# Vector-engine schedule across rounds: the closing solve of tile set 1, one coefficient spread and the step-counter restart moved into the next round's first search

A Trainium2 kernel in raw Bass, reviewed for correctness before it was run.

## The reference

~~~python
import numpy as np
import jax
import jax.numpy as jnp
def _softmax(x, axis=-1):
    return jax.nn.softmax(x, axis=axis)
def _gelu(x):
    return jax.nn.gelu(x, approximate=True)
def _silu(x):
    return jax.nn.silu(x)
def _sigmoid(x):
    return jax.nn.sigmoid(x)
def _layernorm(x, axis=-1, eps=1e-05):
    m = jnp.mean(x, axis=axis, keepdims=True)
    v = jnp.var(x, axis=axis, keepdims=True)
    return (x - m) / jnp.sqrt(v + eps)
def _scatter_add(tgt, idx, src, axis=0):
    return tgt.at[idx].add(src)
def _segment_sum(src, seg, n):
    return jax.ops.segment_sum(src, seg, n)
kernel_name = 'mk_conv_preact_d2_conv_nchw64_r2_66e8d2'
def setup_inputs(seed: int=0):
    np.random.seed(seed)
    _w = jnp.asarray
    def _rec_inputs():
        import jax
        import jax.numpy as jnp
        _gk = jax.random.key(seed)
        x = -0.0003929 + 0.9999 * jax.random.normal(jax.random.fold_in(_gk, 1), (16, 32, 64, 64), jnp.float32)
        return x
    x = _rec_inputs()
    def _L0_conv_setup():
        import jax, jax.numpy as jnp
        import numpy as np
        from jax import lax
        EPS = 1e-05
        def quantize_ternary(w):
            scale = jnp.maximum(jnp.mean(jnp.abs(lax.stop_gradient(w))), EPS)
            ws = w / scale
            wq = lax.stop_gradient(jnp.clip(jnp.round(ws), -1.0, 1.0) - ws) + ws
            return wq * scale
        def conv2d(x, w, b):
            out = lax.conv_general_dilated(x, w, window_strides=(1, 1), padding=[(1, 1), (1, 1)], dimension_numbers=('NCHW', 'OIHW', 'NCHW'))
            return out + b[None, :, None, None]
        key = jax.random.key(seed)
        k1, k2, k3, k4, k5 = jax.random.split(key, 5)
        N, C_in, C_out, H, W, K = (16, 32, 32, 64, 64, 3)
        fan_in = C_in * K * K
        bound = 1.0 / np.sqrt(fan_in)
        x = jax.random.normal(k1, (N, C_in, H, W), dtype=jnp.float32)
        w = jax.random.uniform(k2, (C_out, C_in, K, K), minval=-bound, maxval=bound, dtype=jnp.float32)
        b = jax.random.uniform(k3, (C_out,), minval=-bound, maxval=bound, dtype=jnp.float32)
        w_child = jax.random.uniform(k4, (C_out, C_in, K, K), minval=-bound, maxval=bound, dtype=jnp.float32) * 0.01
        b_child = jnp.zeros((C_out,), dtype=jnp.float32)
        gate = jnp.zeros((1,), dtype=jnp.float32)
        return {'x': x, 'w': w, 'b': b, 'w_child': w_child, 'b_child': b_child, 'gate': gate}
    _L0_conv_all = _L0_conv_setup()
    _L0_conv_in = {k: v for k, v in _L0_conv_all.items() if k in ('w', 'b', 'w_child', 'b_child', 'gate')}
    del _L0_conv_all
    def _L1_conv_setup():
        import jax, jax.numpy as jnp
        import numpy as np
        K_MAX = 5
        PATCH = 4
        DIAG_EPS = 1e-05
        EPS = 1e-10
        def batch_omp(X, D):
            M, B = X.shape
            N = D.shape[1]
            G = D.T @ D + DIAG_EPS * jnp.eye(N, dtype=X.dtype)
            h_bar = (D.T @ X).T
            h = h_bar
            x_stack = None
            L = jnp.ones((B, 1, 1), X.dtype)
            I = jnp.zeros((B, 0), jnp.int32)
            mask = jnp.zeros((B, N), bool)
            bidx = jnp.arange(B)
            for k in range(1, K_MAX + 1):
                scores = jnp.abs(h * (~mask).astype(h.dtype))
                index = jnp.argmax(scores, axis=1).astype(jnp.int32)
                mask = mask.at[bidx, index].set(True)
                if k > 1:
                    G_stack = G[I, index[:, None]]
                    w = jax.scipy.linalg.solve_triangular(L, G_stack[..., None], lower=True)[..., 0]
                    w_corner = jnp.sqrt(jnp.clip(1.0 - jnp.sum(w * w, axis=1, keepdims=True), DIAG_EPS))
                    top = jnp.concatenate([L, jnp.zeros((B, k - 1, 1), X.dtype)], axis=2)
                    bot = jnp.concatenate([w, w_corner], axis=1)[:, None, :]
                    L = jnp.concatenate([top, bot], axis=1)
                I = jnp.concatenate([I, index[:, None]], axis=1)
                h_stack = jnp.take_along_axis(h_bar, I, axis=1)[..., None]
                y = jax.scipy.linalg.solve_triangular(L, h_stack, lower=True)
                x_stack = jax.scipy.linalg.solve_triangular(jnp.swapaxes(L, -1, -2), y, lower=False)[..., 0]
                beta = jnp.einsum('bk,bkn->bn', x_stack, G[I])
                h = h_bar - beta
            coeffs = jnp.zeros((B, N), X.dtype).at[bidx[:, None], I].set(x_stack)
            return coeffs.T
        key = jax.random.key(seed)
        k1, k2 = jax.random.split(key)
        z = jax.random.normal(k1, (32, 32, 64, 64), dtype=jnp.float32)
        dictionary = jax.random.normal(k2, (512, 256), dtype=jnp.float32)
        return {'z': z, 'dictionary': dictionary}
    _L1_conv_all = _L1_conv_setup()
    _L1_conv_in = {k: v for k, v in _L1_conv_all.items() if k in ('dictionary',)}
    del _L1_conv_all
    return {'x': x, 'L0_conv_w': _L0_conv_in['w'], 'L0_conv_b': _L0_conv_in['b'], 'L0_conv_w_child': _L0_conv_in['w_child'], 'L0_conv_b_child': _L0_conv_in['b_child'], 'L0_conv_gate': _L0_conv_in['gate'], 'L1_conv_dictionary': _L1_conv_in['dictionary']}
def reference(x, L0_conv_w, L0_conv_b, L0_conv_w_child, L0_conv_b_child, L0_conv_gate, L1_conv_dictionary):
    import jax
    import jax.numpy as jnp
    def _L0_conv_ref(x, w, b, w_child, b_child, gate):
        import jax, jax.numpy as jnp
        import numpy as np
        from jax import lax
        EPS = 1e-05
        def quantize_ternary(w):
            scale = jnp.maximum(jnp.mean(jnp.abs(lax.stop_gradient(w))), EPS)
            ws = w / scale
            wq = lax.stop_gradient(jnp.clip(jnp.round(ws), -1.0, 1.0) - ws) + ws
            return wq * scale
        def conv2d(x, w, b):
            out = lax.conv_general_dilated(x, w, window_strides=(1, 1), padding=[(1, 1), (1, 1)], dimension_numbers=('NCHW', 'OIHW', 'NCHW'))
            return out + b[None, :, None, None]
        out = conv2d(x, quantize_ternary(w), b)
        child_out = conv2d(x, quantize_ternary(w_child), b_child)
        g = jax.nn.sigmoid(gate)
        return out + g * child_out
    def _L1_conv_ref(z, dictionary):
        import jax, jax.numpy as jnp
        import numpy as np
        K_MAX = 5
        PATCH = 4
        DIAG_EPS = 1e-05
        EPS = 1e-10
        def batch_omp(X, D):
            M, B = X.shape
            N = D.shape[1]
            G = D.T @ D + DIAG_EPS * jnp.eye(N, dtype=X.dtype)
            h_bar = (D.T @ X).T
            h = h_bar
            x_stack = None
            L = jnp.ones((B, 1, 1), X.dtype)
            I = jnp.zeros((B, 0), jnp.int32)
            mask = jnp.zeros((B, N), bool)
            bidx = jnp.arange(B)
            for k in range(1, K_MAX + 1):
                scores = jnp.abs(h * (~mask).astype(h.dtype))
                index = jnp.argmax(scores, axis=1).astype(jnp.int32)
                mask = mask.at[bidx, index].set(True)
                if k > 1:
                    G_stack = G[I, index[:, None]]
                    w = jax.scipy.linalg.solve_triangular(L, G_stack[..., None], lower=True)[..., 0]
                    w_corner = jnp.sqrt(jnp.clip(1.0 - jnp.sum(w * w, axis=1, keepdims=True), DIAG_EPS))
                    top = jnp.concatenate([L, jnp.zeros((B, k - 1, 1), X.dtype)], axis=2)
                    bot = jnp.concatenate([w, w_corner], axis=1)[:, None, :]
                    L = jnp.concatenate([top, bot], axis=1)
                I = jnp.concatenate([I, index[:, None]], axis=1)
                h_stack = jnp.take_along_axis(h_bar, I, axis=1)[..., None]
                y = jax.scipy.linalg.solve_triangular(L, h_stack, lower=True)
                x_stack = jax.scipy.linalg.solve_triangular(jnp.swapaxes(L, -1, -2), y, lower=False)[..., 0]
                beta = jnp.einsum('bk,bkn->bn', x_stack, G[I])
                h = h_bar - beta
            coeffs = jnp.zeros((B, N), X.dtype).at[bidx[:, None], I].set(x_stack)
            return coeffs.T
        D = dictionary / (jnp.linalg.norm(dictionary, axis=0, keepdims=True) + EPS)
        B, C, H, W = z.shape
        p = PATCH
        hb, wb = (H // p, W // p)
        patches = z.reshape(B, C, hb, p, wb, p).transpose(0, 2, 4, 1, 3, 5).reshape(B * hb * wb, C * p * p)
        X = patches.T
        coeffs = batch_omp(X, D)
        X_hat = D @ coeffs
        recon = X_hat.T.reshape(B, hb, wb, C, p, p).transpose(0, 3, 1, 4, 2, 5).reshape(B, C, H, W)
        return recon
    def _gn(v, G=32, eps=1e-05):
        B_, C_, H_, W_ = v.shape
        g = v.reshape(B_, G, C_ // G, H_, W_)
        m = jnp.mean(g, axis=(2, 3, 4), keepdims=True)
        s = jnp.var(g, axis=(2, 3, 4), keepdims=True)
        return ((g - m) / jnp.sqrt(s + eps)).reshape(v.shape)
    def _ln_c(v, eps=1e-06):
        m = jnp.mean(v, axis=1, keepdims=True)
        s = jnp.var(v, axis=1, keepdims=True)
        return (v - m) / jnp.sqrt(s + eps)
    def _ln_t(v, eps=1e-05):
        m = jnp.mean(v, axis=-1, keepdims=True)
        s = jnp.var(v, axis=-1, keepdims=True)
        return (v - m) / jnp.sqrt(s + eps)
    def _to_tokens(v):
        B_, C_, H_, W_ = v.shape
        return v.reshape(B_, C_, H_ * W_).transpose(0, 2, 1)
    def _from_tokens(t, like):
        B_, C_, H_, W_ = like.shape
        return t.transpose(0, 2, 1).reshape(B_, C_, H_, W_)
    x = x + _L0_conv_ref(_gn(x), L0_conv_w, L0_conv_b, L0_conv_w_child, L0_conv_b_child, L0_conv_gate)
    x = x + _L1_conv_ref(_gn(x), L1_conv_dictionary)
    return x
_drawn_inputs = setup_inputs
def setup_inputs(seed=0):
    import zlib
    import numpy as np
    out = dict(_drawn_inputs(seed))
    spreads = {'L0_conv_b_child': (0.0, 0.1)}
    factors = {'L0_conv_w_child': 3.877}
    for name, (base, spread) in spreads.items():
        noise = np.random.default_rng([zlib.crc32(name.encode()), seed]).standard_normal(out[name].shape)
        drawn = base * np.exp(spread * noise) if base else spread * noise
        out[name] = jnp.asarray(drawn.astype(out[name].dtype))
    for name, factor in factors.items():
        out[name] = (out[name] * factor).astype(out[name].dtype)
    return out
~~~

## The kernel before

This version passed the check below.

Parts that the change does not touch are left out, as marked.

~~~python
import numpy as np
import concourse.bass as bass
import concourse.mybir as mybir
from contextlib import ExitStack
F32 = mybir.dt.float32
BF16 = mybir.dt.bfloat16
U32 = mybir.dt.uint32
ALU = mybir.AluOpType
ACT = mybir.ActivationFunctionType
AX = mybir.AxisListType
def build_program(nc, x_in, w_in, b_in, wc_in, bc_in, gate_in, dict_in, out):
    IMAGES, C, H, W = x_in.shape
    P = 128
    ATOM_DIM, ATOMS = dict_in.shape
    PATCH = 4
    GR = H // PATCH
    PIX = GR * W
    PAD_W = W + 2
    STEPS = 5
    IMG_R = 4
    ROUNDS = IMAGES // IMG_R
    TILES = 4
    CHUNKS = ATOMS // P
    TAPS = 9
    HALF = PIX // 2
    GN_EPS = 1e-5
    DIAG_EPS = 1e-5
    SCALE_EPS = 1e-5
    NORM_EPS = 1e-10
    JUNK = 3
    DVE_SQUARES = (1, 3)
    KEPT = 11
    BY_DMA = IMAGES - 2
    ACT_TERMS = [(1, 1, 1, 1)] * (ROUNDS - 1) + [(2, 2, 1, 1)]
    ctx = ExitStack()
    with ctx:
        def sb(name, shape, dt=F32):
            return ctx.enter_context(nc.sbuf_tensor(name, shape, dt))
        def sem(name):
            return ctx.enter_context(nc.semaphore(name))
        gram_dram = nc.dram_tensor("gram", [ATOMS, ATOMS], F32, kind="Internal").ap()
# ... lines 42 to 97 left out
        def three_images(t):
            return t.bitcast(BF16)[:, 0:3 * (GR + 1) * W].rearrange("p (a g w) -> p a g w", a=3, w=W)
        unread = three_images(z[:, 0:2, :].rearrange("p m n -> p (m n)"))
        unread_first = three_images(diag[1][:, :, :, :].rearrange("p t j n -> p (t j n)"))
        iota_i = junk[:, 0:2, :].rearrange("p a n -> p (a n)").bitcast(U32)
        spare_z = z[:, :, :].rearrange("p m n -> p (m n)")
        def terms_of(r, m):
            if r < ROUNDS - 1:
                return coef[:, (m + 2) % IMG_R, :, :].rearrange("p (i t) n -> p i t n", i=1)
            first = 2 * ATOMS * sum(ACT_TERMS[r][:m])
            part = spare_z[:, first:first + 2 * ATOMS * ACT_TERMS[r][m]]
            return part.rearrange("p (i t n) -> p i t n", t=2, n=ATOMS)
        first = 2 * ATOMS * sum(ACT_TERMS[ROUNDS - 1])
        last_coef_t = spare_z[:, first:first + CHUNKS * 2 * P].rearrange("p (k n) -> p k n", k=CHUNKS)
        h = [ctx.enter_context(nc.psum_tensor(f"h{s}", [P, TILES, ATOMS], F32)) for s in range(2)]
        conv_ps = ctx.enter_context(nc.psum_tensor("conv_ps", [P, 2, HALF], F32))
        back_ps = [ctx.enter_context(nc.psum_tensor(f"back_ps{b}", [P, 2, 2 * P], F32)) for b in range(2)]
        def halves(t):
            return [t[:, 0:2, :], t[:, 2:4, :]]
        end_ps = [back_ps, back_ps, halves(h[0]), halves(h[1])]
        final_ps = conv_ps[:, 0, :].rearrange("p (k n) -> p k n", k=CHUNKS)
# ... lines 119 to 179 left out
        def image_parts(f, m):
            b = xb[:, m]
            inner = slice(0, (PATCH - 1) * C)
            return [part[:, :, 1:W + 1] for part in (xa[:, m, 1:GR], b[:, 0:GR - 1],
                                                     xa[inner, m, 0:1], b[inner, GR - 1:GR])]
        def hold(eng, signal, value):
            eng.wait_ge(signal, value)
        @block.sync
        def _(sp):
            def rows_of(image, q):
                return image[:, q:H:PATCH, :]
            def channels(q):
                return slice(q * C, (q + 1) * C)
            def source(n):
                return x_in[n] if isinstance(n, int) else x_in[bass.ds(n, 1)].rearrange("a c r w -> (a c) r w")
            def load_a(n, m):
                src = source(n)
                for q in range(PATCH):
                    down = q // (PATCH - 1)
                    sp.dma_start(xa[channels(q), m, down:GR + down, 1:W + 1], rows_of(src, q)).then_inc(xa_loaded[m], 16)
            def load_b(n, part, loaded):
                src = source(n)
                for q in range(PATCH):
                    up = q // (PATCH - 1)
                    sp.dma_start(part[channels(q), 0:GR - up, 1:W + 1], rows_of(src, q + 1)).then_inc(loaded, 16)
            def for_all_groups(t):
                return t.rearrange("(a o) n -> a o n", a=1).to_broadcast([PATCH, C, t.shape[1]])
            for i, w_d in enumerate([w_in, wc_in]):
                sp.dma_start(w_raw[:, i, :],
# ... lines 209 to 223 left out
            def store(r, m):
                n = IMG_R * r + m
                if n < BY_DMA:
                    sp.wait_ge(y_added[n % 2], 16 * (n // 2 + 1))
                else:
                    sp.wait_ge(image_added[n - BY_DMA], 2)
                dst = out[n] if isinstance(n, int) else out[bass.ds(n, 1)].rearrange("a c r w -> (a c) r w")
                src = x1[:, n % KEPT, :]
                for q in range(PATCH):
                    sp.dma_start(rows_of(dst, q), src[channels(q)].rearrange("p (g w) -> p g w", w=W)).then_inc(
                        place_stored[n] if n < IMAGES - KEPT else y_stored, 16)
            def body(r, front, more, behind):
                if behind:
                    store(r - 1, 0)
                if front and more:
                    loads_ahead(r + 1)
                if behind:
                    for m in range(1, IMG_R):
                        store(r - 1, m)
            loads_ahead(0)
            sp.wait_ge(gram_sb_done, 1)
            sp.dma_start(gram_dram.rearrange("(k p) a -> p k a", p=P), gram[:, :, :]).then_inc(gram_stored, 16)
            body(0, True, True, False)
            for r in range(1, ROUNDS - 2):
                body(r, True, True, True)
            body(ROUNDS - 2, True, False, True)
            body(ROUNDS - 1, False, False, True)
            for m in (0, 1, 3):
                store(ROUNDS - 1, m)
# ... lines 253 to 256 left out
        def _(pool):
# ... lines 258 to 277 left out
            def gather(r, s, k):
                hold(pool, idx_ready[s], (STEPS - 1) * r + k + 1)
                for t in range(TILES):
                    pool.indirect_dma_start(out=rows[s][:, k, t, :], out_offset=None, in_=gram_dram[:, :],
                                            in_offset=bass.IndirectOffsetOnAxis(ap=idx_u[s][:, k, t:t + 1], axis=0)
                                            ).then_inc(rows_in[s][t], 16)
# ... lines 284 to 300 left out
        def _(pe):
            def mm(dst, lhs, rhs, start, stop, skip=False):
                return nc.tensor.matmul(dst, lhs, rhs, start=start, stop=stop, skip_group_check=skip)
            pe.wait_ge(const_done, 1)
            pe.wait_ge(w_sum_ready, 1)
            mm(conv_ps[:, 0, 0:2], ones, w_sum[:, :], True, True).then_inc(w_sum_ps, 1)
            def x_sums(f):
                pe.wait_ge(x_stats, 2 * IMG_R * (f + 1))
                mm(conv_ps[:, 0, 0:2 * IMG_R], same_channel[:, :], sum_x[:, :, :].rearrange("p a m -> p (a m)"),
                   True, True).then_inc(x_stats_ps, 1)
            pe.wait_ge(w_scaled, 1)
            pe.wait_ge(x_sum_3, 1)
# ... lines 313 to 330 left out
            def y_sums(f):
                pe.wait_ge(y_stats, IMG_R * (f + 1))
                mm(conv_ps[:, 0, 0:3 * IMG_R], same_channel[:, :], sum_1[:, :, :].rearrange("p a m -> p (a m)"),
                   True, True).then_inc(y_stats_ps, 1)
            def conv(f, m):
                n = IMG_R * f + m
# ... lines 337 to 341 left out
                for b in range(2):
                    if not (isinstance(f, int) and f == 0 and m == 0):
                        hold(pe, x1_done, 2 * n - 1 + b)
                    for i, kx in enumerate((0, 2, 1)):
                        if kx == 1 and b == 0:
                            pe.wait_ge(w_mid_ready, f + 1)
                        wk = w_mid[:, m, :] if kx == 1 else w_taps[:, kx, :]
                        rows_ = slice(b * GR // 2, (b + 1) * GR // 2)
                        for half, src in enumerate((xa[:, m], xb[:, m])):
                            part = slice(half * P // 2, (half + 1) * P // 2)
                            last = mm(conv_ps[part, b, :], wk[:, part], src[:, rows_, kx:kx + W], i == 0, i == 2, True)
                    last.then_inc(conv_done, 1)
            def correlate(f, s):
                if not (isinstance(f, int) and f == 0):
                    pe.wait_ge(h_read[s], STEPS * f)
                for t in range(TILES):
# ... lines 358 to 360 left out
                    for c in range(PATCH):
                        last = mm(h[s][:, t, :], zt[:, c, :], d_sb[:, c, :], t % 2 == 0 and c == 0, c == PATCH - 1, True)
                    if t % 2:
                        last.then_inc(h_ready[s], 1)
            def update(r, s, k):
                for t in range(TILES):
                    pe.wait_ge(rows_in[s][t], 16 * ((STEPS - 1) * r + k + 1))
                    pe.wait_ge(diag_ready[s], TILES * (r * (STEPS - 1) + k) + t + 1)
                    for j in range(k + 1):
                        last = mm(h[s][:, t, :], diag[s][:, t, j, :], rows[s][:, j, t, :], False, j == k, True)
                    if t % 2:
                        last.then_inc(h_ready[s], 1)
            def keep_busy(bank, products):
                for _ in range(products):
                    mm(bank, ident[:, :], d_sb[:, 0, :], True, True)
            def coef_transposes(r, m, dst=back_ps[0]):
                n = IMG_R * r + m
# ... lines 378 to 381 left out
                for i in range(ACT_TERMS[r][m] + 1):
                    if i == ACT_TERMS[r][m]:
                        pe.wait_ge(coef_ready, n + 1)
                    for k in range(CHUNKS):
                        for t in range(2):
                            part = coef[:, m, t, :] if i == ACT_TERMS[r][m] else of_act[:, i, t, :]
                            last = mm(dst[:, k, t * P:(t + 1) * P], part[:, k * P:(k + 1) * P], ident[:, :],
                                      i == 0 and k == 0 and t == 0, i == ACT_TERMS[r][m], True)
                last.then_inc(coef_t_ps, 1)
            def add_atoms(n, half, to, rows_t=coef_t):
                pe.wait_ge(coef_t_done, n + 1)
                for c2 in range(2):
                    for k in range(CHUNKS):
                        last = mm(to[:, c2, :], d_t[:, k, 2 * half + c2, :], rows_t[:, k, :], c2 == 0 and k == 0,
                                  k == CHUNKS - 1, True)
                last.then_inc(recon_ps, 1)
            def reconstruct(r, m):
# ... lines 399 to 425 left out
            pe.wait_ge(d_t_done, 1)
            def body(r, front, behind):
                f = r + 1
                b = r - 1
                idle_bank = conv_ps[:, 1, 0:ATOMS] if behind else back_ps[1][:, 0, :]
                if behind:
                    coef_transposes(b, 0)
                    reconstruct(b, 0)
# ... lines 434 to 436 left out
                update(r, 0, 0)
                if behind:
                    coef_transposes(b, 1)
                    reconstruct(b, 1)
# ... lines 441 to 443 left out
                if front:
                    conv(f, 0)
                else:
                    keep_busy(idle_bank, 8)
                update(r, 0, 1)
                if front:
                    conv(f, 1)
                else:
                    keep_busy(idle_bank, 8)
                update(r, 1, 1)
                if front:
                    conv(f, 2)
                else:
                    keep_busy(idle_bank, 8)
                update(r, 0, 2)
                if front:
                    conv(f, 3)
                else:
                    keep_busy(idle_bank, 6)
                if behind:
                    coef_transposes(b, 2)
                update(r, 1, 2)
                if behind:
                    reconstruct(b, 2)
                else:
                    keep_busy(idle_bank, 7)
                if front:
                    y_sums(f)
                update(r, 0, 3)
                if behind:
                    coef_transposes(b, 3)
                    reconstruct(b, 3)
                else:
                    keep_busy(idle_bank, 8)
                update(r, 1, 3)
                if front:
                    correlate(f, 0)
            body(0, True, False)
            for r in range(1, ROUNDS - 1):
                body(r, True, True)
            body(ROUNDS - 1, False, True)
            last_images()
        @block.scalar
        def _(act):
# ... lines 488 to 520 left out
            def image_of(t, n):
                return t[:, n % KEPT, :]
            def out_conv(f, m):
                n = IMG_R * f + m
# ... lines 525 to 614 left out
            x_statistics(1, 3, unread_first)
            def body(r, front, behind):
                f = r + 1
                b = r - 1
                if behind:
                    copy_coef(b, 0)
                if front and behind:
                    for m in range(IMG_R):
                        x_statistics(f, m)
# ... lines 624 to 626 left out
                diags(r, 0, 0)
                if behind:
                    out_back(b, 0)
                if front:
                    norm_x(f, 0)
                scores(r, 0, 1)
                if behind:
                    copy_coef(b, 1)
                    make_terms(b, 2)
# ... lines 636 to 638 left out
                diags(r, 1, 0)
                if behind:
                    out_back(b, 1)
                scores(r, 1, 1)
# ... lines 643 to 663 left out
                if front:
                    out_conv(f, 3)
                if behind:
                    copy_coef(b, 2)
                scores(r, 1, 3)
# ... lines 669 to 671 left out
                diags(r, 0, 3)
                if behind:
                    out_back(b, 2)
                if front:
                    root(y_var, y_root, 1, f)
                scores(r, 0, 4)
                if behind:
                    copy_coef(b, 3)
                diags(r, 1, 3)
                if front:
                    norm_y(f, 0)
                    norm_y(f, 1)
                if behind:
                    out_back(b, 3)
                scores(r, 1, 4)
                if front:
# ... lines 688 to 691 left out
                    scores(f, 0, 0)
            body(0, True, False)
            for r in range(1, ROUNDS - 1):
                body(r, True, True)
            body(ROUNDS - 1, False, True)
            make_terms(ROUNDS - 1, 0)
            make_terms(ROUNDS - 1, 1)
# ... lines 699 to 711 left out
        def _(dve):
            v = nc.vector
            n = 0
            def step(ins):
                nonlocal n
                n += 1
                ins.then_inc(dve_step, 1)
                return n
            def after(count):
                dve.wait_ge(dve_step, count)
            def sync():
                after(n)
            def restart():
                nonlocal n
                sync()
# ... lines 727 to 749 left out
            step(v.memset(w_taps[:, :, :], 0.0))
            def together(*parts):
                parts = list(parts)
                while parts:
                    for part in list(parts):
                        if next(part, parts) is parts:
                            parts.remove(part)
                        else:
                            yield
            def run(*parts):
                for _ in together(*parts):
                    pass
            def variance(f, which, sums, done):
# ... lines 763 to 765 left out
                c = step(v.tensor_scalar(g[:, first:3, :].rearrange("p a m -> p (a m)"),
                                         conv_ps[:, 0, 0:(3 - first) * IMG_R], 1.0 / (H * W), None, ALU.mult))
                yield
                if which:
# ... lines 770 to 780 left out
            def norm_params(f, which, root_done, done):
# ... lines 782 to 791 left out
                after(c)
                c = step(v.tensor_scalar(g[:, 7, :], g[:, 7, :], 0.5, None, ALU.mult))
                yield
                after(c)
                c = step(v.reciprocal(g[:, 8, :], g[:, 7, :]))
                c2 = step(v.tensor_scalar(g[:, 10, :], g[:, 1, :], b_eff[:, 0:1], None, ALU.add))
                yield
                after(c)
# ... lines 800 to 815 left out
            def signed_search(k):
                return k < STEPS - 1
            def all_picked(s):
                after(picked_h[s])
                dve.sem_inc(h_read[s], 1)
            def scan(r, s, k, other=iter(()), read=None):
                signed = signed_search(k)
                for t in range(TILES):
                    if t % 2 == 0:
                        hold(dve, score_ready[s], 2 * (STEPS * r + k) + t // 2 + 1)
                    c = step(v.max(out=top[s][:, t, 0:16:2], in_=score[s][:, t, :]))
                    if t == 0 and read is not None:
                        all_picked(read)
                    next(other, None)
                next(other, None)
                after(c)
                if signed:
                    c = step(v.tensor_scalar(top[s][:, :, 1:8:2], top[s][:, :, 0:8:2], -1.0, None, ALU.mult))
                    next(other, None)
                    next(other, None)
                    after(c)
                for t in range(TILES):
                    if signed:
                        step(v.max_index(out=top_i[s][:, t, :], in_max=top[s][:, t, 0:8], in_values=h[s][:, t, :]))
                    else:
                        step(v.max_index(out=top_i[s][:, t, :], in_max=top[s][:, t, 0:16:2], in_values=score[s][:, t, :]))
                    next(other, None)
                    next(other, None)
                picked_h[s] = n
                for _ in other:
                    pass
            def select(r, s, k, other=iter(())):
# ... lines 848 to 851 left out
                else:
                    R = 2 * (k + 1) if signed_search(k) else k + 1
                    ranked, used = enc[s][:, :, 0:R], keep[s][:, :, 0:R]
                    by_rank = rank[:, 0 if signed_search(k) else 1, 0:R].rearrange("p (a c) -> p a c", a=1).to_broadcast([P, TILES, R])
                    if k == 1:
                        old = idx_u[s][:, 0, :].rearrange("p (t a) -> p t a", a=1)
                        step(v.tensor_tensor(used, top_i[s][:, :, 0:R], old.to_broadcast([P, TILES, R]), ALU.is_equal))
                        c = step(v.tensor_tensor(ranked, top_i[s][:, :, 0:R], by_rank, ALU.add))
                        next(other, None)
                    else:
                        near = top_i[s][:, :, 0:R].rearrange("p t (c a) -> p t c a", a=1).to_broadcast([P, TILES, R, k])
                        old = idx_u[s][:, 0:k, :].rearrange("p j (t a) -> p t a j", a=1).to_broadcast([P, TILES, R, k])
# ... lines 864 to 866 left out
                        c = step(v.tensor_reduce(used, taken[s][:, :, 0:R, 0:k], AX.X, ALU.max))
                        next(other, None)
                    after(c)
                    c = step(v.scalar_tensor_tensor(out=ranked, in0=used, scalar=65536.0, in1=ranked, op0=ALU.mult, op1=ALU.add))
                    next(other, None)
                    after(c)
                    c = step(v.tensor_reduce(best[s][:, :], ranked, AX.X, ALU.min))
                    next(other, None)
                    after(c)
                    c = step(v.tensor_scalar(idx_u[s][:, k, :], best[s][:, :], ATOMS - 1, None, ALU.bitwise_and))
                    next(other, None)
                    next(other, None)
                after(c)
                if k < STEPS - 1:
                    dve.sem_inc(idx_ready[s], 1)
            def mask_of(r, s, k, tile):
                return mask[s][:, k - 1, tile, :]
            junk_n = [0]
            def pick(r, s, t, k, source, dst):
                if junk_n[0] >= JUNK:
                    after(junk_c[junk_n[0] % JUNK])
                place = junk[:, junk_n[0] % JUNK, :]
                c = step(v.scalar_tensor_tensor(out=place, in0=mask_of(r, s, k, t), scalar=1.0,
                                                in1=source, op0=ALU.mult, op1=ALU.mult, accum_out=dst))
                junk_c[junk_n[0] % JUNK] = c
                junk_n[0] += 1
            junk_c = [0] * JUNK
            def value_at_best(s, k):
                R = 2 * (k + 1)
# ... lines 896 to 903 left out
            valued = [0, 0]
            def extract(r, s, k, chain, other=iter(())):
                if k == 0:
                    return
                marked = []
                for t in range(TILES):
                    marked.append(step(v.tensor_scalar(mask_of(r, s, k, t), iota_short[:, :], idx_u[s][:, k, t:t + 1], None,
                                                       ALU.is_equal)))
                if signed_search(k):
                    other = together(value_at_best(s, k), other)
                for j in range(k):
                    for t in range(TILES):
# ... lines 916 to 919 left out
                        pick(r, s, t, k, rows[s][:, j, t, :], g_at[s][:, t, j:j + 1])
                        next(other, None)
                picked_g[s] = n
                for _ in other:
                    pass
                if signed_search(k):
                    return
                for t in range(TILES):
                    pick(r, s, t, k, h[s][:, t, :], h_at[s][:, t:t + 1])
                    next(chain)
                valued[s] = picked_h[s] = n
            def solve(r, s, k):
                T = TILES
                if k == 0:
# ... lines 934 to 944 left out
                    dve.sem_inc(dx_ready[s], 1)
                    return
                w = n_inv[s][:, :, 0:k, 0]
                after(picked_g[s])
                if k == 1:
                    c = step(v.scalar_tensor_tensor(out=n_inv[s][:, :, 1, 0], in0=g_at[s][:, :, 0], scalar=-1.0,
                                                    in1=g_at[s][:, :, 0], op0=ALU.mult, op1=ALU.mult))
                    step(v.tensor_scalar(n_inv[s][:, :, 1, 1], g_at[s][:, :, 0], -1.0, None, ALU.mult))
                    yield
                else:
                    yield from new_row(s, k, w)
                    c = n_row[s]
# ... lines 957 to 972 left out
                if k < STEPS - 1:
                    dve.sem_inc(dx_ready[s], 1)
                else:
                    c = step(v.tensor_reduce(x_last[s][:, :, :], dx[s][:, :, :, :].rearrange("p k t j -> p t j k"), AX.X, ALU.add))
                    yield
# ... lines 978 to 980 left out
            def new_row(s, k, w):
                T = TILES
# ... lines 983 to 996 left out
                after(c)
                n_row[s] = step(v.tensor_reduce(n_inv[s][:, :, k, 0:k + 1], prod[s][:, :, 0:k + 1, 0:k], AX.X, ALU.add, negate=True))
                yield
            def spread(r, m):
                s = m // 2
                if r == ROUNDS - 1 and m >= 2:
# ... lines 1003 to 1005 left out
                for j in range(STEPS - ACT_TERMS[r][m]):
                    added = []
                    for t in range(2):
                        tile = 2 * (m % 2) + t
                        x = x_last[s][:, tile, j:j + 1]
                        if j == 0:
                            added.append(step(v.tensor_scalar(coef[:, m, t, :], iota_short[:, :], idx_0[s][:, r % 2, tile:tile + 1],
                                                              x, ALU.is_equal, ALU.mult)))
                        else:
                            after(before[t])
                            added.append(step(v.scalar_tensor_tensor(out=coef[:, m, t, :], in0=mask_of(r, s, j, tile), scalar=x,
# ... lines 1017 to 1021 left out
            dve.wait_ge(w_loaded, 16 * 2)
            step(v.tensor_reduce(w_sum[:, :], w_raw[:, :, :], AX.X, ALU.add, apply_absolute_value=True))
            sync()
            dve.sem_inc(w_sum_ready, 1)
            dve.wait_ge(w_sum_ps, 1)
            step(v.tensor_scalar(w_scale[:, 0:2], conv_ps[:, 0, 0:2], 1.0 / (PATCH * C * C * TAPS), SCALE_EPS, ALU.mult, ALU.max))
            sync()
            dve.sem_inc(w_scaled, 1)
            step(v.tensor_scalar(w_scale[:, 2:4], w_scale[:, 0:2], 0.5, None, ALU.mult))
            dve.wait_ge(gate_done, 1)
            sync()
            for i in range(2):
                step(v.tensor_scalar(w_tmp[:, 0, :], w_raw[:, i, :], w_scale[:, 2 + i:3 + i], w_scale[:, i:i + 1], ALU.is_gt, ALU.mult))
                step(v.tensor_scalar(w_tmp[:, 1, :], w_raw[:, i, :], -1.0, w_scale[:, 2 + i:3 + i], ALU.mult, ALU.is_gt))
                sync()
                step(v.tensor_scalar(w_tmp[:, 1, :], w_tmp[:, 1, :], w_scale[:, i:i + 1], None, ALU.mult))
                sync()
                step(v.tensor_tensor(w_raw[:, i, :], w_tmp[:, 0, :], w_tmp[:, 1, :], ALU.subtract))
                sync()
            step(v.scalar_tensor_tensor(out=w_tmp[:, 2, :], in0=w_raw[:, 1, :], scalar=gate[:, 1:2], in1=w_raw[:, 0, :],
                                        op0=ALU.mult, op1=ALU.add))
            dve.wait_ge(b_loaded, 16 * 2)
            step(v.scalar_tensor_tensor(out=b_eff[:, :], in0=b_raw[:, 1:2], scalar=gate[:, 1:2], in1=b_raw[:, 0:1],
                                        op0=ALU.mult, op1=ALU.add))
            sync()
            for tap in range(TAPS):
                step(v.transpose(w_t[:, tap, :], w_tmp[:, 2, :].rearrange("p (i t) -> p t i", t=TAPS)[:, tap, :]))
            sync()
            for p in range(PATCH):
                held_rows = (0, 1, 2, -1) if p < 2 else (1, 2, 3, 4)
                for q in range(PATCH):
                    ky = held_rows[q] - p + 1
                    if 0 <= ky < 3:
                        part = slice(q * C, (q + 1) * C)
                        step(v.tensor_copy(w_taps[part, :, p * C:(p + 1) * C], w_t[part, 3 * ky:3 * ky + 3, :]))
            sync()
            dve.sem_inc(w_ready, 1)
            dve.wait_ge(xa_loaded[IMG_R - 1], 16 * PATCH)
            step(v.tensor_reduce(sum_x[:, 0, IMG_R - 1:IMG_R], xa[:, IMG_R - 1, :, 1:W + 1].rearrange("p (a g) w -> p a g w", a=1),
                                 AX.XY, ALU.add))
            sync()
            dve.sem_inc(x_sum_3, 1)
            dve.wait_ge(const_done, 1)
            run(variance(0, 0, x_stats_ps, x_var))
            run(norm_params(0, 0, x_root, x_params))
            def apply_norm_x(m):
                if m > 0:
                    dve.wait_ge(xb_loaded[m], 16 * PATCH)
                for part in image_parts(0, m) if m > 0 else image_parts(0, 0)[0::2]:
                    n_part = part.shape[0]
                    c = step(v.tensor_scalar(part, part, gn[0:n_part, 0, 8, m:m + 1], gn[0:n_part, 0, 9, m:m + 1],
                                             ALU.mult, ALU.add))
                after(c)
                dve.sem_inc(x_normed, 1)
            apply_norm_x(0)
            run(middle_taps())
            for m in range(1, IMG_R):
                apply_norm_x(m)
            dve.wait_ge(d_sq_ps, 1)
            step(v.tensor_copy(d_norm[:, 0, :], back_ps[0][:, 0, :]))
            sync()
            dve.sem_inc(d_nrm, 1)
            dve.wait_ge(d_root, 1)
            step(v.reciprocal(d_norm[:, 2, :], d_norm[:, 1, :]))
            sync()
            step(v.tensor_tensor(d_norm[:, 3, :], d_norm[:, 2, :], d_norm[:, 0, :], ALU.mult))
            sync()
            step(v.tensor_tensor(d_norm[:, 2, :], d_norm[:, 3, :], d_norm[:, 1, :], ALU.add))
            sync()
            step(v.tensor_scalar(d_norm[:, 3, :], d_norm[:, 2, :], 0.5, NORM_EPS, ALU.mult, ALU.add))
            sync()
            step(v.reciprocal(d_norm[:, 2, :], d_norm[:, 3, :]))
            sync()
            for c in range(PATCH):
                step(v.tensor_tensor(d_sb[:, c, :], d_sb[:, c, :], d_norm[:, 2, :], ALU.mult))
            sync()
            dve.sem_inc(d_ready, 1)
            for m in DVE_SQUARES:
                dve.wait_ge(x1_done, 2 * m + 2)
                c = step(v.scalar_tensor_tensor(out=z[:, m, :], in0=x1[:, m, :], scalar=1.0, in1=x1[:, m, :],
                                                op0=ALU.mult, op1=ALU.mult, accum_out=sum_1[:, 2, m:m + 1]))
                after(c)
                dve.sem_inc(y_stats, 1)
            run(variance(0, 1, y_stats_ps, y_var))
            run(norm_params(0, 1, y_root, y_params))
            for m in range(IMG_R):
                c = step(v.tensor_scalar(z[:, m, :], x1[:, m, :], gn[:, 1, 8, m:m + 1], gn[:, 1, 9, m:m + 1],
                                         ALU.mult, ALU.add))
                after(c)
                dve.sem_inc(z_done, 1)
            dve.wait_ge(gram_ps, 1)
            for k in range(CHUNKS):
                step(v.tensor_copy(gram[:, k, :], h[1][:, 2 * k, :]))
            sync()
            for k in range(CHUNKS):
                step(v.scalar_tensor_tensor(out=gram[:, k, k * P:(k + 1) * P], in0=ident[:, :], scalar=DIAG_EPS,
                                            in1=gram[:, k, k * P:(k + 1) * P], op0=ALU.mult, op1=ALU.add))
            sync()
            dve.sem_inc(gram_sb_done, 1)
            def body(r, front, behind):
                f = r + 1
                restart()
                junk_n[0] = 0
                nothing = iter(())
                chain = [nothing, nothing]
                for k in range(STEPS):
                    rows_of = spread(r - 1, 3) if behind and k == 1 else nothing
                    beside = [nothing] * 4
                    if front and k == 0:
                        beside[1] = variance(f, 0, x_stats_ps, x_var)
                        beside[2] = norm_params(f, 0, x_root, x_params)
                    if front and k == 3:
                        beside[3] = variance(f, 1, y_stats_ps, y_var)
                    if front and k == 4:
                        beside[0] = norm_params(f, 1, y_root, y_params)
                    if k:
                        scan(r, 0, k, together(chain[1], beside[0]), 1)
                    else:
                        scan(r, 0, k)
                    select(r, 0, k, rows_of)
                    chain[0] = solve(r, 0, k)
                    extract(r, 0, k, chain[0])
                    scan(r, 1, k, together(chain[0], beside[1]), 0)
                    if k == 0 and behind:
                        rows_of = spread(r - 1, 2)
                    if k == STEPS - 1:
                        rows_of = spread(r, 0)
                    select(r, 1, k, rows_of)
                    if not front and k == STEPS - 1:
                        run(rows_of)
                        run(spread(r, 1))
                    if k < STEPS - 1:
                        run(beside[2], rows_of)
                    chain[1] = solve(r, 1, k)
                    extract(r, 1, k, chain[1], beside[3])
                all_picked(1)
                run(chain[1], rows_of)
                if front:
                    run(spread(r, 1))
            body(0, True, False)
            for r in range(1, ROUNDS - 1):
                body(r, True, True)
            body(ROUNDS - 1, False, True)
            sync()
            for m in range(2, IMG_R):
                run(spread(ROUNDS - 1, m))
            for m in range(2, IMG_R):
                n = IMG_R * (ROUNDS - 1) + m
                image = x1[:, n % KEPT, :].rearrange("p (n c) -> p c n", c=PATCH)
                for q, half in enumerate((1, 0)):
                    part = image[:, 2 * half:2 * half + 2, :]
                    dve.wait_ge(recon_ps, 2 * n + q + 1)
                    v.tensor_tensor(part, part, end_ps[m][half][:, :, :], ALU.add).then_inc(image_added[m - 2], 1)
_INS = ['x', 'L0_conv_w', 'L0_conv_b', 'L0_conv_w_child', 'L0_conv_b_child', 'L0_conv_gate', 'L1_conv_dictionary']
def kernel(**inputs):
    import numpy as _np
    import concourse.bacc as _bacc
    from concourse import mybir as _mybir
    from concourse.bass_utils import run_bass_kernel_spmd as _run
    nc = _bacc.Bacc("TRN2", target_bir_lowering=False, num_devices=1)
    arrays, args = {}, []
    for name in _INS:
        a = _np.ascontiguousarray(inputs[name])
        arrays[f"in_{name}"] = a
        args.append(nc.dram_tensor(f"in_{name}", a.shape, _mybir.dt.from_np(a.dtype), kind="ExternalInput").ap())
    result = nc.dram_tensor("out_0", inputs['x'].shape, _mybir.dt.float32, kind="ExternalOutput").ap()
    build_program(nc, *args, result)
    r = _run(nc, [arrays], core_ids=[0])
    return r.results[0]["out_0"]
~~~

## The change

The vector engine used to finish each round but the last by running the rest of the last solve of set 1 beside what was left of the spread of image 0, and then the spread of image 1 with nothing beside it. `body` now returns that solve as a generator, and the next round interleaves it with its first scan. `spread(r - 1, 1)` runs next to the first solve of set 0. The restart of the step counter moves behind these pieces, so the counts they wait on stay valid until they have finished.

~~~diff
--- before.py
+++ after.py
@@ -1117,14 +1117,12 @@
                 step(v.scalar_tensor_tensor(out=gram[:, k, k * P:(k + 1) * P], in0=ident[:, :], scalar=DIAG_EPS,
                                             in1=gram[:, k, k * P:(k + 1) * P], op0=ALU.mult, op1=ALU.add))
             sync()
             dve.sem_inc(gram_sb_done, 1)
-            def body(r, front, behind):
+            def body(r, front, behind, last_solve=iter(())):
                 f = r + 1
-                restart()
-                junk_n[0] = 0
                 nothing = iter(())
-                chain = [nothing, nothing]
+                chain = [nothing, last_solve]
                 for k in range(STEPS):
                     rows_of = spread(r - 1, 3) if behind and k == 1 else nothing
                     beside = [nothing] * 4
                     if front and k == 0:
@@ -1133,15 +1131,17 @@
                     if front and k == 3:
                         beside[3] = variance(f, 1, y_stats_ps, y_var)
                     if front and k == 4:
                         beside[0] = norm_params(f, 1, y_root, y_params)
-                    if k:
-                        scan(r, 0, k, together(chain[1], beside[0]), 1)
-                    else:
-                        scan(r, 0, k)
+                    scan(r, 0, k, together(chain[1], beside[0]), 1 if k else None)
                     select(r, 0, k, rows_of)
                     chain[0] = solve(r, 0, k)
                     extract(r, 0, k, chain[0])
+                    if k == 0:
+                        if behind:
+                            run(chain[0], spread(r - 1, 1))
+                        restart()
+                        junk_n[0] = 0
                     scan(r, 1, k, together(chain[0], beside[1]), 0)
                     if k == 0 and behind:
                         rows_of = spread(r - 1, 2)
                     if k == STEPS - 1:
@@ -1154,15 +1154,14 @@
                         run(beside[2], rows_of)
                     chain[1] = solve(r, 1, k)
                     extract(r, 1, k, chain[1], beside[3])
                 all_picked(1)
-                run(chain[1], rows_of)
-                if front:
-                    run(spread(r, 1))
-            body(0, True, False)
+                run(rows_of)
+                return chain[1]
+            last_solve = body(0, True, False)
             for r in range(1, ROUNDS - 1):
-                body(r, True, True)
-            body(ROUNDS - 1, False, True)
+                last_solve = body(r, True, True, last_solve)
+            run(body(ROUNDS - 1, False, True, last_solve))
             sync()
             for m in range(2, IMG_R):
                 run(spread(ROUNDS - 1, m))
             for m in range(2, IMG_R):
~~~

## The check

The check is the build for the chip, then a run in the instruction-level simulator with its race detector on. The run must end, and the outputs must be finite and agree with the reference within bounds. The ways it can end:

A. it passes
B. a data race: two accesses to the same memory (SBUF, PSUM or DRAM) that nothing orders, a PSUM bank conflict among them
C. a semaphore race: a wait that different increments can meet, or an increment or clear that is not ordered with a wait and can change what the wait sees
D. deadlock or hang: instructions wait on each other for ever, whether the build finds the cycle, the simulator stops, or the run times out
E. NaN or inf turns up in an output or on the way
F. wrong values: finite, but they differ from the reference by more than the check allows
G. a read of memory that was never written or still holds another tile's data, or an access out of bounds
H. the build refuses the kernel: no space, an operand or instruction that the hardware rules do not allow, or a check of the builder such as low-precision accumulation
I. the chip stops the program with an error

## The review, before the run

**Order of spreads and `coef_ready`.** PE waits for `coef_ready >= n + 1`, so images must be published in order.
- The new order is `spread(r,0)` at k = 4, `spread(r,1)` after the next round's `select(r+1,0,0)`, then images 2 and 3 at k = 0 and k = 1. The order holds.
- The last round keeps its own `run(spread(r, 1))` under `not front`, so no spread is lost or doubled.

**Data the late spread reads.** Safe.
- `idx_0[s][:, r % 2, …]` is indexed by round parity, so `select(r,0,0)` should leave round r-1's half intact.
- `mask[0]` is next written in `extract(r,0,1)`. `x_last[0]` is next written in the k = 4 solve.

**The deferred solve of set 1.** Safe.
- It reads `g_at[1]`, `h_at[1]`, `n_inv[1]` and `dx[1]`, while `scan(r,0,0)` and `select(r,0,0)` touch set 0.
- Its waits, such as `after(picked_g[s])`, run before the moved `restart()`, so those counts are still valid.
- `spread(r-1,2)` needs `x_last[1]`, and it runs after the restart's `sync()`.

**PE and ACT cycles.** No cycle found.
- `update(r,0,0)` needs `idx_ready[0]` and the diagonals. Both come from work DVE does before or within `run(chain[0], spread(r - 1, 1))`.
- PE's `coef_transposes(b,1)` comes after `update(r,0,0)`, so the later spread blocks nothing DVE is waiting for.
- `h_read[0]` and `h_read[1]` still get five increments per round.

**Junk ring.** `extract` returns at once for k = 0, so no pick precedes the restart. `junk_n[0] = 0` beside it drops the old `junk_c` counts. Safe.

**Step counts held across the restart.** This place deserves the least trust. `after(count)` is a bare `dve.wait_ge(dve_step, count)`, and `restart()` begins the count again. A recorded count that outlives the restart can then be far too large.
- `scan(r,0,0)` ends with `picked_h[s] = n`, so `picked_h[0]` holds a count from before the restart.
- The new code then calls `restart()`.
- Next comes `scan(r, 1, 0, together(chain[0], beside[1]), 0)`, with `read` = 0.
- After its first `v.max`, that scan runs `all_picked(0)`, which is `after(picked_h[0])`.

Numbers for round 0: the visible setup issues at least 74 steps (12 `w_taps` copies, 9 transposes, 14 norm steps, 8 gram steps and others). `scan(0,0,0)` adds 4 max, 1 negate and 4 max_index. `picked_h[0]` is therefore above 80.

After the restart only one step, the first max, has been issued when DVE waits for `dve_step >= 80+`. Only DVE's own later instructions raise `dve_step`, and they sit behind that wait in an in-order queue. DVE stops for good. `h_read[0]` and `idx_ready[1]` stop with it, and the other engines follow.

The old code avoided this. Its restart came before `scan(r,0,0)`, so `picked_h[0]` was recorded afresh before set 1's scan used it. The old k = 0 scan passed no `read`, so a stale `picked_h[1]` was never waited on either.

The one escape is that the hidden tail of `restart()` also zeroes `picked_h`. The old version had no need for that, and `junk_n` is reset outside `restart()`, which suggests the function resets only `n` and the semaphore. The diff adds no reset of `picked_h`. A suitable repair is `picked_h[0] = 0` beside `junk_n[0] = 0`, valid because the restart's `sync()` has already completed those reads.

**Numerics, shapes, build.** No operand, dtype or shape changes. `last_solve=iter(())` as a default is an empty iterator and harmless.

Chances: A 15%, B 3%, C 3%, D 75%, E 0.5%, F 2%, G 0.5%, H 0.5%, I 0.5%.

Forecast: D

## The result

The version deadlocked.

~~~text
DeadlockException: Deadlock detected!
simulate(): machine quiescent with 14 timeline(s) still parked — deadlock:
  core 0 I-129: parked on SemWait { wait: SyncWait { sync_type: semaphore, id: 138, ant_name: Some("conv_done"), wait_mode: sem_ge_imm, wait_value: Some(10), wait_reg: None }, receive_overhead_ns: 0 }
  core 0 I-2288: parked on SemWait { wait: SyncWait { sync_type: semaphore, id: 132, ant_name: Some("x_var"), wait_mode: sem_ge_imm, wait_value: Some(2), wait_reg: None }, receive_overhead_ns: 8 }
  core 0 I-2290: parked on DeviceAcquire { device: Engine { engine: Activation, component: WAIT_STAGE }, role: OTHER, parts: DeviceParts { mask: 65535, mode: 0 } }
  core 0 I-2291: parked on DeviceAcquire { device: Engine { engine: Activation, component: WAIT_STAGE }, role: OTHER, parts: DeviceParts { mask: 65535, mode: 0 } }
  core 0 I-2292: parked on DeviceAcquire { device: Engine { engine: Activation, component: WAIT_STAGE }, role: OTHER, parts: DeviceParts { mask: 65535, mode: 0 } }
  core 0 I-2293: parked on DeviceAcquire { device: Engine { engine: Activation, component: WAIT_STAGE }, role: OTHER, parts: DeviceParts { mask: 65535, mode: 0 } }
  core 0 I-2295: parked on DeviceAcquire { device: Engine { engine: Activation, component: WAIT_STAGE }, role: OTHER, parts: DeviceParts { mask: 65535, mode: 0 } }
  core 0 I-3491: parked on SemWait { wait: SyncWait { sync_type: semaphore, id: 184, ant_name: Some("dve_step"), wait_mode: sem_ge_imm, wait_value: Some(152), wait_reg: None }, receive_overhead_ns: 11 }
  core 0 I-350: parked on SemWait { wait: SyncWait { sync_type: semaphore, id: 151, ant_name: Some("idx_ready1"), wait_mode: sem_ge_imm, wait_value: Some(1), wait_reg: None }, receive_overhead_ns: 8 }
  core 0 I-918: parked on DeviceAcquire { device: Engine { engine: PE, component: WAIT_STAGE }, role: OTHER, parts: DeviceParts { mask: 65535, mode: 0 } }
  core 0 I-918: parked on SemWait { wait: SyncWait { sync_type: semaphore, id: 162, ant_name: Some("diag_ready0"), wait_mode: sem_ge_imm, wait_value: Some(1), wait_reg: None }, receive_overhead_ns: 29 }
  core 0 I-920: parked on DeviceAcquire { device: Engine { engine: PE, component: WAIT_STAGE }, role: OTHER, parts: DeviceParts { mask: 65535, mode: 0 } }
  Core 0: DVE waits for an instruction of its own.
  Core 0: DVE is stuck at I-3491 (EventSemaphore, just before kernel.py:935): dve_step (Sem184) is 1 and must be >= 152. DVE I-3492 (TensorTensor, kernel.py:935) would add 1, but comes 1 instruction after this wait, on the same engine; 1586 more instructions would add to it.
[cut]
~~~

## The repair

A later version passed the same check. Against the failing version:

~~~diff
--- before.py
+++ after.py
@@ -810,19 +810,20 @@
                                                     in1=w_taps[:, 1, :], op0=ALU.mult, op1=ALU.add))
                     yield
                 after(c)
                 dve.sem_inc(w_mid_ready, 1)
             picked_g = [0, 0]
             picked_h = [0, 0]
             def signed_search(k):
                 return k < STEPS - 1
             def all_picked(s):
-                after(picked_h[s])
+                if picked_h[s]:
+                    after(picked_h[s])
                 dve.sem_inc(h_read[s], 1)
             def scan(r, s, k, other=iter(()), read=None):
                 signed = signed_search(k)
                 for t in range(TILES):
                     if t % 2 == 0:
                         hold(dve, score_ready[s], 2 * (STEPS * r + k) + t // 2 + 1)
                     c = step(v.max(out=top[s][:, t, 0:16:2], in_=score[s][:, t, :]))
                     if t == 0 and read is not None:
                         all_picked(read)
@@ -1134,19 +1135,19 @@
                         beside[0] = norm_params(f, 1, y_root, y_params)
                     scan(r, 0, k, together(chain[1], beside[0]), 1 if k else None)
                     select(r, 0, k, rows_of)
                     chain[0] = solve(r, 0, k)
                     extract(r, 0, k, chain[0])
                     if k == 0:
                         if behind:
                             run(chain[0], spread(r - 1, 1))
                         restart()
-                        junk_n[0] = 0
+                        junk_n[0] = picked_h[0] = 0
                     scan(r, 1, k, together(chain[0], beside[1]), 0)
                     if k == 0 and behind:
                         rows_of = spread(r - 1, 2)
                     if k == STEPS - 1:
                         rows_of = spread(r, 0)
                     select(r, 1, k, rows_of)
                     if not front and k == STEPS - 1:
                         run(rows_of)
                         run(spread(r, 1))
~~~

## Which parts matter

Each of these was run through the same check:

- only the part of the repair at lines 819 to 819 (from `after(picked_h[s])`) of the failing version: deadlocked, as before
- only the part of the repair at lines 1143 to 1143 (from `junk_n[0] = 0`) of the failing version: passed the check

## Why

**The fault.** After its last `max_index`, `scan` stores `picked_h[s] = n`, a count of DVE steps. `all_picked(s)` later waits for that count through `after(picked_h[s])`, which is `dve.wait_ge(dve_step, count)`. The change moved `restart()`, which begins the count again, between the recording and the wait for set 0.

The order in `body(0, True, False)` is as follows.

1. `scan(r, 0, k, together(chain[1], beside[0]), 1 if k else None)` runs with k = 0. After its last `max_index` it stores `picked_h[0]`, with all set-up steps already counted in `n`.
2. `select` follows. `extract` returns at once for k = 0.
3. `behind` is false, so only `restart()` and `junk_n[0] = 0` run. `dve_step` begins again, but `picked_h[0]` keeps its old value.
4. `scan(r, 1, k, together(chain[0], beside[1]), 0)` issues its first `v.max`, which raises `dve_step` to 1.
5. `all_picked(0)` then waits for the old count.

The message shows this state: `dve_step (Sem184) is 1 and must be >= 152`. The 1 is the first `v.max`, and 152 is the count from before the restart.

On the DVE queue the wait, I-3491, comes first. The next instruction that would add to `dve_step`, I-3492, comes one place later, and the tool counts 1586 more that would add to it. DVE therefore waits for increments that stand behind its own wait.

The name `kernel.py:935` belongs to the following TensorTensor. It falls in the left-out part of `solve` for k = 0, which the scan reaches by `next(other, None)` straight after `all_picked`.

**The other parked entries.** `idx_ready1` with wait value 1 is the r = 0, k = 0 value of `gather` for set 1. The increment comes from `select(r, 1, k, …)`, behind the stuck wait. `diag_ready0` with value 1 is PE's first `update` on set 0. It needs diagonals; the `dx_ready[0]` increment of `solve`, on which they presumably wait (the code of `diags` is left out), stands behind the stuck wait. `variance(f, 0, …)`, which the `x_var` wait needs, is `beside[1]` of the same stuck scan.

**The repair.** The line `junk_n[0] = picked_h[0] = 0` decides: alone it passed the check. After it `all_picked(0)` waits for 0, which is already met.

This is a cure and does not merely silence the check. `restart()` begins with `sync()`, so every earlier step, the `max_index` reads of `h[0]` included, has finished before the count begins again. The increment of `h_read[0]` therefore still comes after those reads. Later scans record fresh counts before anyone waits for them.

The `if picked_h[s]:` line alone deadlocked as before, because 152 is not zero. Beside the reset it only skips a wait for 0, and it has no part in the cure.

**Not settled.** The tail of `restart()` is left out, so how it clears the semaphore is not shown. `all_picked` also increments `h_read` between the wait and I-3492. Whether that increment is folded into I-3491 is not shown.

## On a chip

It would hang there too (not run on a chip): the only increments still to come for the wait are later instructions of the same engine. This rests on the code and on the Trainium skill: "TensorE: Matmul & The Clock Gate" gives the Vector engine's queue as strict FIFO, and "Debugging Trainium Hangs" lists unsatisfiable semaphore waits as a cause of hangs.

## The review in hindsight

The review forecast D and named the cause. The deciding step was to look for a count that is recorded before the moved `restart()` and waited for after it: "`picked_h[0]` holds a count from before the restart". It then followed that count to `all_picked(0)`, behind the first `v.max` of set 1's scan.

The bound held. It foresaw one step issued against a wait above 80, and the tool printed 1 against 152. Its 80 was a lower bound taken from the visible set-up code. One item in it was miscounted: `CHUNKS` is 2, so the visible gram steps are 4 and not 8, but the other visible steps still carry the sum past 80.

It also compared with the old order, in which `picked_h[0]` was recorded after the restart and the k = 0 scan passed no `read`. That explains why the earlier version passed.

The one doubt it left, a reset inside the hidden tail of `restart()`, was rightly kept open, and the run closed it. The repair it proposed, `picked_h[0] = 0` beside `junk_n[0] = 0`, is the part that passed alone. One detail elsewhere does not hold for round 0: `behind` is false there, so `run(chain[0], spread(r - 1, 1))` is not executed and the first solve of set 0 runs inside the scan of set 1, behind the stuck wait. The forecast did not rest on it.

## What to carry to other kernels

When a counter restart is moved, list every variable that stores a count and place its recording and each wait on it before or after the new restart. A count recorded before and waited for after can exceed anything the engine has issued, and the engine then waits for its own later instructions. Before such a count is reset to zero, check that the restart first waits for every step the count stands for. A guard that only tests for zero does not help while the stale count is not zero.
